# A change to a kernel

A Trainium2 kernel in raw Bass. Each change is traced through the code before it is run; then its result is given, and at the end why.

## The inputs

The reference program's inputs, by name, type and shape:

~~~text
L0_attn_x: float32 [8, 512, 128]
L0_attn_ln_gamma: float32 [128]
L0_attn_ln_beta: float32 [128]
L0_attn_W_in: float32 [128, 512]
L0_attn_conv_w: float32 [256, 1, 4]
L0_attn_conv_b: float32 [256]
L0_attn_A_log: float32 [16]
L0_attn_B_mat: float32 [16, 256]
L0_attn_C_mat: float32 [256, 16]
L0_attn_D_vec: float32 [256]
L0_attn_Wd: float32 [256, 256]
L0_attn_bd: float32 [256]
L0_attn_W_out: float32 [256, 128]
L0_ffn_router_w: float32 [128, 8]
L0_ffn_router_b: float32 [8]
L0_ffn_expert_w: float32 [8, 128, 128]
L0_ffn_expert_b: float32 [8, 128]
L1_attn_w_Q: float32 [128, 128]
L1_attn_w_K: float32 [128, 128]
L1_attn_w_V: float32 [128, 128]
L1_ffn_ew: float32 [6, 3]
L1_ffn_act_w: float32 [6]
L1_ffn_We: float32 [20, 128, 128]
L1_ffn_be: float32 [20, 128]
L1_ffn_Wq: float32 [6, 128, 128]
L1_ffn_Wk: float32 [6, 128, 128]
L1_ffn_Wv: float32 [6, 128, 128]
L1_ffn_Wo: float32 [6, 128, 128]
L1_ffn_ln_g: float32 [128]
L1_ffn_ln_b: float32 [128]
~~~

## The kernel

This version passes the check below. Parts that the changes do not touch are left out, as marked.

~~~python
from contextlib import ExitStack
import concourse.bass as bass
from concourse import mybir
F32 = mybir.dt.float32
BF16 = mybir.dt.bfloat16
ACT = mybir.ActivationFunctionType
ALU = mybir.AluOpType
AX = mybir.AxisListType
P = 128
NB = 8
L = 512
D = 128
NT = L // P
DI = 256
NH = DI // P
NS = 16
KC = 4
NE = 8
# ... lines 19 to 22 left out
RING = 4
# ... lines 24 to 27 left out
TWO_ONES = 1.00193786621093750
# ... lines 29 to 32 left out
def need(e, sem, value):
    if isinstance(value, int) and value <= 0:
        return
    e.wait_ge(sem, value)
def build(nc, a):
# ... lines 38 to 41 left out
    x2T_d, x2_d, x3_d = f("x2T_d", (NB, P, L)), f("x2_d", (NB, P, NT * D)), f("x3_d", (NB, P, NT * D))
    nodes_d = f("nodes_d", (NODES * NB, P, L))
    with ExitStack() as ctx:
# ... lines 45 to 63 left out
        w_out = sb("w_out", [P, NH, D])
        woh = sb("woh", [P, NH, D])
# ... lines 66 to 71 left out
        xw = sb("xw", [P, NE * D])
        xb = sb("xb", [NE, D])
        wc = sb("wc", [P, 3, P])
        lngb = sb("lngb", [P, 2, D])
# ... lines 76 to 78 left out
        qst = big[:, 0:8192].bitcast(BF16).rearrange("p (u h n) -> p u h n", u=RING, h=HU)
        kst = big[:, 8192:16384].bitcast(BF16).rearrange("p (u h n) -> p u h n", u=RING, h=HU)
        kst_f = big[:, 8192:16384].rearrange("p (u n) -> p u n", u=RING)
        PT = big[:, 16384:24576].rearrange("p (k h c n) -> p k h c n", k=2, h=GH, c=2)
        wk = big[:, 16384:30720]
        at = sb("at", [P, 15 * 1024])
# ... lines 85 to 91 left out
        q_sb = [cut(L) for _ in range(RING)]
# ... lines 93 to 118 left out
        mv2 = cut2(NT * 2).rearrange("p (t s) -> p t s", t=NT)
        rs2, rs20 = cut2(NT), cut2(NT)
# ... lines 121 to 132 left out
        tg = cutw(NH * L).rearrange("p (h n) -> p h n", h=NH)
# ... lines 134 to 140 left out
        x2w, x2Tw, esum = cutw(L), cutw(L), cutw(L)
# ... lines 142 to 148 left out
        mgT = cutw(L)[0:NE, :]
        sta = cutw(NT * 6).rearrange("p (t s) -> p t s", t=NT)
        mva = cutw(NT * 2).rearrange("p (t s) -> p t s", t=NT)
        mvb = cutw(NT * 2).rearrange("p (t s) -> p t s", t=NT)
        rsa, rsa0, rsb, rsb0 = cutw(NT), cutw(NT), cutw(NT), cutw(NT)
        scaled = [x.rearrange("p h n -> p (h n)").rearrange("p (e d) -> p e d", e=NE) for x in (ab, rl)]
        pk_sb = at[:, 0:NODES * PKC].rearrange("p (c n) -> p c n", c=NODES)
        po_sb = at[:, NODES * PKC:NODES * (PKC + WN)].rearrange("p (c n) -> p c n", c=NODES)
        bv_sb = at[:, NODES * (PKC + WN):NODES * (PKC + WN + 1)]
        wv = lambda c, n: pk_sb[:, c, PK.index(n) * P:(PK.index(n) + 1) * P]
        vec = lambda c, i: pk_sb[:, c, len(PK) * P + i:len(PK) * P + i + 1]
        bx0, bx1 = bank_x[:, 0, :], bank_x[:, 1, :]
        sec = lambda t, h: t[:, h * 512:(h + 1) * 512]
        s_w = sem("weights_in")
        s_id = sem("identity_ready")
        s_c = sem("constants_ready")
        s_w2 = sem("other_weights_in")
        N_W, N_W2 = 7, 9
        block = ctx.enter_context(nc.Block())
        S = {}
        credit = []
        def now(e, name, b, n=1, k=None):
            e.wait_ge(S[name], n * b + (n if k is None else k) + 1)
        def before(e, name, b, n=1):
            e.wait_ge(S[name], n * b + 1)
        def names(prefix, *ns):
            for n in ns:
                S[prefix + n] = sem(prefix + n)
                if prefix in ("a_", "b_"):
                    credit.append(S[prefix + n])
        passed = sem("wait_passed")
        names("p_", "ev", "in", "mm", "out")
        names("a_", "x", "mv", "rs", "rs_link", "hn", "hT_ps", "hT_ev", "win_ps", "xs_ev", "tg", "g_ev", "yh", "th", "xs", "z_ps", "z_ev",
# ... lines 182 to 188 stand in the diff
              "kf_ev", "qf_ev", "q_ev", "v_ev", "ot_ev", "mT_ev", "pv_ev", "cT_ev", "wo_ev", "x3T_ev", "sp", "stk0", "stk1", "stk2",
              "stk3", "m_dma", "s_ps", "red", "nm_ok", "st_ps", "ex", "pv_ps", "store", "link", "pool", "sum", "xlink", "plink",
              "x2in", "x3", "x3out", "mv", "rs", "ones")
        class Kind:
            pass
        UC, U = 2 * NB, 2 * NB + NODES * NB
        QC, QU = UC // RING, U // RING
        U_LAST = (NODES - 1) * NB
        kc, kn = Kind(), Kind()
        kc.node, kc.hd, kc.terms, kc.loads_qk, kc.loads_v = False, 8, TERMS_8, 1, 1
        kn.node, kn.hd, kn.terms, kn.loads_qk, kn.loads_v = True, 16, TERMS_16, 3, 2
        for c in (kc, kn):
            c.R = len(c.terms) * c.hd
            c.R3 = c.R + 3
            c.np_ = HU * c.hd
            c.scale = float(c.hd) ** -0.5
        def at_(c, q, r):
            x = Kind()
            x.q, x.r = q + r // RING, r % RING
            x.u = RING * x.q + x.r
            if isinstance(q, int):
                if not 0 <= x.u < U:
                    return None
                c = kc if x.u < UC else kn
            x.c, x.un = c, x.u - UC
            x.b = 2 * x.q + x.r // 2
            x.half = x.r % 2
            x.turn = x.q - QC * c.node
            return x
        def only(x, node):
            return x if x is not None and x.c.node == node else None
        def units(e, body):
            for r in range(RING):
                body(kc, 0, r)
            with e.Fori(1, QC - 1) as it:
                for r in range(RING):
                    body(kc, it, r)
            for q in (QC - 1, QC):
                for r in range(RING):
                    body(None, q, r)
            with e.Fori(QC + 1, QU - 2) as it:
                for r in range(RING):
                    body(kn, it, r)
            for q in (QU - 2, QU - 1):
                for r in range(RING):
                    body(kn, q, r)
        def final(x):
            if x is None or not isinstance(x.un, int) or x.un < U_LAST:
                return None
            return x.un - U_LAST
        def stacked(x):
            n = 16 * 2 * len(x.c.terms) * (x.turn + 1)
            return n + 16 * 2 * len(kc.terms) * QC if x.c.node else n
# ... lines 242 to 250 left out
        def paced(x, node, first):
            return node if x.c.node else first
# ... lines 253 to 261 left out
        def batch(b):
            return not isinstance(b, int) or 0 <= b < NB
        @block.sync
        def _(sp):
# ... lines 266 to 275 left out
            def when(*waits):
                for x, v in waits:
                    need(sp, x, v)
                    if not isinstance(v, int):
                        sp.sem_inc(passed, 1)
            def tokens(t, i):
                return t[bass.ds(i, 1)].rearrange("o (t p) d -> p (o t) d", p=P)
            def body(b):
                if batch(b):
                    when((S["a_hn"], b + 1))
                    sp.dma_start(xt, tokens(a["x"], b)).then_inc(S["a_x"], 16)
                if isinstance(b, int) and b == 0:
                    weights(first_weights, s_w)
                if isinstance(b, int) and b == 1:
# ... lines 290 to 292 left out
                if batch(b):
                    when((S["a_mb_ev"], b + 2))
                    for t, first in ((0, COL), (1, 0)):
                        sp.dma_start(dB_d[bass.ds(b, 1)][:, :, t, :].rearrange("o n l -> (o n) l"),
                                     dbx[first:first + NS, :]).then_inc(S["a_dB_out"], 16)
# ... lines 298 to 301 left out
            sp.dma_start(hs_d.rearrange("b n l -> (b n) l"), hs).then_inc(S["r_out"], 16)
            sp.wait_ge(S["r_out"], 16)
            def load_qk(x):
                if x is None:
                    return
                t, done = st_qk[x.half], S[f"c_qk{x.half}"]
                when((S["c_kh_ps"], x.u - 1), *[(S["c_qh_ps"], x.un - 1)] * x.c.node)
                if x.c.node:
                    when((S["c_store"], 16 * (x.un + 1)))
                    sp.dma_start(t[:, 0:WA], row(w_d, x.un // NB)[:, 0:WA]).then_inc(done, 16)
                    sp.dma_start(t[:, WA:WA + L], row(nodes_d, x.un)).then_inc(done, 16)
                    sp.dma_start(t[:, WA + L:WA + 2 * L], row(nodes_d, (x.un // 40) * NB + x.un % NB)).then_inc(done, 16)
                else:
                    sp.dma_start(t[:, WA:WA + L], row(x2T_d, x.u // 2)).then_inc(done, 16)
            def load_v(x):
                if x is None:
                    return
                t, done = st_v[x.half], S[f"c_v{x.half}"]
                when((S["c_v_ev"], x.u - 1))
                if x.c.node:
                    when((S["c_store"], 16 * (x.un + 1)))
                    sp.dma_start(t[:, 0:P], row(w_d, x.un // NB)[:, WA:WA + P]).then_inc(done, 16)
                    sp.dma_start(t[:, P:P + L], row(nodes_d, ((x.un // NB + 1) // 2) * NB + x.un % NB)).then_inc(done, 16)
                else:
                    sp.dma_start(t[:, P:P + L], row(x2T_d, x.u // 2)).then_inc(done, 16)
            def load_o(x):
                x = only(x, True)
                if x is None:
                    return
                when((S["c_wo_ev"], x.un - 1))
                sp.dma_start(st_o[x.half], row(w_d, x.un // NB)[:, WA + P:WN]).then_inc(S[f"c_o{x.half}"], 16)
            def stack(x):
                if x is None:
                    return
# ... lines 336 to 341 stand in the diff
                when((S["c_sp"], 2 * x.u + 2))
                for i, (part, _) in enumerate(x.c.terms):
                    sp.dma_start(qst[i * x.c.hd:(i + 1) * x.c.hd, x.r, :, :], q_parts[0:n, part, :]).then_inc(done, 16)
            def store(x):
                x = only(x, True)
                if x is None or final(x) is not None:
                    return
                when((S["c_store"], 16 * (NB + x.un)), (S["c_wo_ev"], x.un + 1))
                sp.dma_start(row(nodes_d, x.un + NB), no_sb).then_inc(S["c_store"], 16)
            def store_x3(x):
                x = only(x, False)
                if x is None or not x.half:
                    return
                when((S["c_store"], 16 * x.b), (S["c_x3T_ev"], x.b + 1))
                sp.dma_start(row(nodes_d, x.b), no_sb).then_inc(S["c_store"], 16)
                sp.dma_start(row(x3_d, x.b), x3s).then_inc(S["c_x3out"], 16)
            def load_x2(x):
                x = only(x, False)
                if x is None or not x.half:
                    return
                when((S["c_x3"], x.b))
                sp.dma_start(x2s, row(x2_d, x.b)).then_inc(S["c_x2in"], 16)
            def load_x3(x):
                j = final(x)
                if j is None:
                    return
                when((S["f_z"], j))
                sp.dma_start(x2s, row(x3_d, j)).then_inc(S["f_x3_in"], 16)
            def store_out(x):
                j = final(x)
                if j is None:
                    return
                when((S["f_y"], j + 1))
                sp.dma_start(tokens(a["out"], j), x3s.rearrange("p (t d) -> p t d", t=NT)).then_inc(S["f_out"], 16)
            def body(b):
                b0, b2 = b - 1, b - 3
                if batch(b0):
                    when((S["b_mv"], b0 + 1))
                    sp.dma_start(xt, tokens(a["x"], b0)).then_inc(S["b_x"], 16)
                if batch(b):
                    when((S["b_c_ps"], 2 * b + 1))
                    sp.dma_start(hsb, row(hs_d, b)).then_inc(S["b_hs"], 16)
                if isinstance(b, int) and b == 1:
                    sp.wait_ge(S["p_ev"], 2)
                    sp.dma_start(w_d.rearrange("c p n -> p c n"), po_sb).then_inc(S["p_out"], 16)
                if isinstance(b, int) and b == NB + 1:
                    sp.wait_ge(S["b_outT"], 16 * (NB - 2) + 1)
                    sp.wait_ge(S["p_out"], 16)
                    load_qk(at_(kc, 0, 0))
# ... lines 391 to 397 stand in the diff
                    sp.dma_start(row(x2_d, b2), x2w).then_inc(S["b_out"], 16)
                    when((S["b_x2T_ev"], b2 + 2))
                    sp.dma_start(row(x2T_d, b2), x2Tw).then_inc(S["b_outT"], 16)
            staged(sp, body, 4)
            sp.wait_ge(S["b_out"], 16 * NB + 1)
            sp.wait_ge(S["b_outT"], 16 * NB + 1)
            load_v(at_(kc, 0, 1))
            load_qk(at_(kc, 0, 2))
            stack(at_(kc, 0, 1))
            load_qk(at_(kc, 0, 3))
            stack(at_(kc, 0, 2))
            def body(c, q, r):
                load_qk(at_(c, q, r + 4))
                load_v(at_(c, q, r + 2))
                load_x2(at_(c, q, r))
                store(at_(c, q, r - 1))
                load_o(at_(c, q, r + 1))
                load_x3(at_(c, q, r - 1))
                store_out(at_(c, q, r - 2))
                stack(at_(c, q, r + 3))
                store_x3(at_(c, q, r - 1))
            units(sp, body)
            load_x3(at_(kn, QU - 1, RING - 1))
            for r in (RING - 2, RING - 1):
                store_out(at_(kn, QU - 1, r))
            sp.wait_ge(S["c_store"], 16 * NODES * NB)
            sp.wait_ge(S["c_x3out"], 16 * NB)
            sp.wait_ge(S["f_out"], 16 * NB)
        @block.gpsimd
        def _(pool):
            for x in credit:
                pool.sem_inc(x, 1)
            pool.memset(ident[:, :], 0.0).then_inc(s_id, 1)
            pool.memset(identb[:, :], 0.0).then_inc(s_id, 1)
# ... lines 432 to 444 left out
            pool.wait_ge(s_c, 7 + NE)
            def rstd(mv_, t0, t1, eps, ready, link, done):
                pool.wait_ge(*ready)
                pool.tensor_tensor(t0, mv_[:, :, 1], eps, ALU.add).then_inc(link[0], 1)
                pool.wait_ge(*link)
                pool.tensor_tensor(t1, t0, half[:, :], ALU.pow).then_inc(done, 1)
            with pool.Fori(0, NB) as b:
                rstd(mva, rsa0, rsa, eps_ln[:, :], (S["a_mv"], b + 2), (S["a_rs_link"], b + 2), S["a_rs"])
            def in_parts(src, dst, base, done, n):
                pool.tensor_copy(dst[:, 0, :], src).then_inc(S["c_pool"], 1)
                need(pool, S["c_pool"], base + 1)
                pool.tensor_tensor(src, src, dst[:, 0, :], ALU.subtract).then_inc(S["c_pool"], 1)
                need(pool, S["c_pool"], base + 2)
                pool.sem_inc(passed, 1)
                pool.tensor_copy(dst[:, 1, :], src).then_inc(S["c_pool"], 1)
                need(pool, S["c_pool"], base + 3)
                pool.tensor_tensor(dst[:, 2, :], src, dst[:, 1, :], ALU.subtract).then_inc(done, n)
            def split(x):
                if x is None:
                    return
                base = 3 * UC + 6 * x.un if x.c.node else 3 * x.u
                before_ = at_(x.c, x.q, x.r - 1)
                if before_ is not None:
                    need(pool, S[f"c_stk{before_.r}"], stacked(before_))
                need(pool, S["c_kf_ev"], x.u + 1)
                pool.sem_inc(passed, 1)
                in_parts(kf, kp_, base, S["c_sp"], 1 if x.c.node else 2)
                if x.c.node:
                    need(pool, S["c_qf_ev"], x.un + 1)
                    pool.sem_inc(passed, 1)
                    in_parts(qf, qp, base + 3, S["c_sp"], 1)
            def residual_rstd(x):
                x = only(x, False)
# ... lines 478 to 512 stand in the diff
            z3, x33 = (t.rearrange("p (t d) -> p t d", t=NT) for t in (zn, x2s))
            def final_sum(x):
                j = final(x)
                if j is None:
                    return
                rstd(mv, rs0, rs, eps_node[:, :], (S["f_mv"], j + 1), (S["f_rs_link"], j + 1), S["f_rs"])
                need(pool, S["f_x3_in"], 16 * (j + 1))
                pool.tensor_tensor(x33, x33, b3, ALU.add).then_inc(S["f_plink"], 1)
                need(pool, S["f_nm"], j + 1)
                pool.tensor_tensor(z3, z3, g3, ALU.mult).then_inc(S["f_plink"], 1)
                need(pool, S["f_plink"], 2 * j + 2)
                pool.tensor_tensor(zn, zn, x2s, ALU.add).then_inc(S["f_z"], 1)
            def final_rstd(x):
                j = final(x)
                if j is None:
                    return
                rstd(mv2, rs20, rs2, eps_ln[:, :], (S["f_mv2"], j + 1), (S["f_rs2_link"], j + 1), S["f_rs2"])
            def body(c, q, r):
                residual_rstd(at_(c, q, r - 1))
                final_sum(at_(c, q, r - 1))
                split(at_(c, q, r + 3))
                final_rstd(at_(c, q, r - 1))
            units(pool, body)
            end = at_(kn, QU - 1, RING - 1)
            final_sum(end)
            final_rstd(end)
        @block.scalar
        def _(act):
            act.wait_ge(s_w, 16 * N_W)
            act.wait_ge(s_c, 7 + NE)
            act.activation(aneg[:, 0:1], alog[:, :], ACT.Exp).then_inc(S["r_A"], 1)
            act.wait_ge(S["r_A"], 1)
            act.activation(aneg[:, 1:2], aneg[:, 0:1], ACT.Copy, scale=-1.0).then_inc(S["r_A"], 1)
            def body(b):
                b0, b1, b2 = b, b - 1, b - 2
                if batch(b0):
                    now(act, "a_hT_ps", b0)
                    before(act, "a_win_ps", b0)
                    act.activation(hT, bank_m[:, :], ACT.Identity, bias=gb[:, 1:2], scale=gb[:, 0:1]).then_inc(S["a_hT_ev"], 1)
                if batch(b2):
                    now(act, "a_z_ev", b2, NH)
                    before(act, "a_sp", b2)
# ... lines 555 to 559 left out
                if batch(b1):
                    now(act, "a_yh", b1)
                    now(act, "a_g_ev", b1)
                    act.activation(tg, yh, ACT.Tanh).then_inc(S["a_th"], 1)
                if batch(b0):
                    now(act, "a_win_ps", b0)
                    before(act, "a_yh", b0)
                    act.activation(cbuf[:, :, KC:KC + L], bx0.rearrange("p (h n) -> p h n", h=NH), ACT.Copy).then_inc(S["a_xs_ev"], 1)
                    before(act, "a_xs", b0)
                    act.activation(tg, bx1.rearrange("p (h n) -> p h n", h=NH), ACT.Tanh, scale=0.5).then_inc(S["a_tg"], 1)
                if batch(b2):
                    now(act, "a_mb_ps", b2)
                    before(act, "a_dB_out", b2, 32)
# ... lines 573 to 578 left out
            def ev_qT(x):
# ... lines 580 to 583 left out
                need(act, S["c_wo_ev"], x.un - RING + 1)
                act.activation(q_sb[x.r], bank_m[:, :], ACT.Identity, bias=st_qk[x.half][:, 3 * P:3 * P + 1]).then_inc(S["c_q_ev"], 1)
            def ev_kh(x):
# ... lines 587 to 589 left out
                if x.c.node:
                    need(act, S["c_sp"], 2 * x.u - 1)
                    act.activation(kf, bank_m[:, :], ACT.Identity, bias=st_qk[x.half][:, 3 * P + 1:WA]).then_inc(S["c_kf_ev"], 1)
                else:
                    need(act, S["c_sp"], 2 * x.u)
                    act.activation(kf, bank_m[:, :], ACT.Copy).then_inc(S["c_kf_ev"], 1)
            def ev_qh(x):
# ... lines 597 to 600 left out
                need(act, S["c_sp"], 2 * x.u)
# ... lines 602 to 619 left out
                if x is None:
                    return
                G = 2 * x.u + k
                need(act, S["c_pv_ps"], 2 * G + 2)
                need(act, S["c_ot_ps"], G)
                act.activation(ot_sb, bank_o[:, :], ACT.Copy).then_inc(S["c_pv_ev"], 1)
            def ev_cT(x):
                x = only(x, True)
                if x is None:
                    return
                need(act, S["c_cT_ps"], x.un + 1)
                need(act, S["c_wo_ps"], x.un)
                act.activation(ctxT, bank_m[:, :], ACT.Copy).then_inc(S["c_cT_ev"], 1)
            def ev_x3T(x):
                x = only(x, False)
                if x is None or not x.half:
                    return
                need(act, S["c_x3T_ps"], x.b + 1)
                need(act, S["c_store"], 16 * x.b)
                act.activation(no_sb, bank_m[:, :], ACT.Copy).then_inc(S["c_x3T_ev"], 1)
            def ev_final(x):
                j = final(x)
                if j is None:
                    return
                need(act, S["f_tT_ps"], j + 1)
                need(act, S["f_nm"], j)
                act.activation(nT, bank_m[:, :], ACT.Copy).then_inc(S["f_tT_ev"], 1)
            def exp(x, k, i):
                G = 2 * x.u + k
                kp, h = i // GH, i % GH
                need(act, S["c_st_ps"], 8 * G + i + 1)
                if h == 0:
                    need(act, S["c_pv_ps"], 2 * (G - 1) + kp + 1)
                act.activation(PT[:, kp, h, :, :], bank_x[:, i % 2, :].rearrange("p (c n) -> p c n", c=2),
# ... lines 654 to 665 stand in the diff
            def body(b):
                b1, b2 = b - 1, b - 2
                if batch(b1):
                    now(act, "b_xT_ps", b1)
                    before(act, "b_e_ps", b1, NT)
                    act.activation(hT, bank_m[:, :], ACT.Copy).then_inc(S["b_xT_ev"], 1)
                if batch(b2):
                    scale(b2, NT - 1)
                if batch(b1):
                    now(act, "b_lg", b1)
                    before(act, "b_mg", b1)
                    for t in range(NT):
                        act.activation(lge[:, t, :], lg[:, t, :], ACT.Exp, bias=nmx[:, t:t + 1],
                                       accum_out=sm[:, t:t + 1]).then_inc(S["b_ex"], 1)
                    now(act, "b_mg", b1)
                    scale(b1, 0)
                    now(act, "b_mgT_ps", b1)
                    before(act, "b_yb_ps", b1)
                    act.activation(mgT, bank_m[0:NE, :], ACT.Copy).then_inc(S["b_mgT_ev"], 1)
                    scale(b1, 1)
                if batch(b2):
                    now(act, "b_x2T_ps", b2)
                    before(act, "b_outT", b2, 16)
                    act.activation(x2Tw, bank_m[:, :], ACT.Copy).then_inc(S["b_x2T_ev"], 1)
                if batch(b1):
                    scale(b1, 2)
                if isinstance(b, int) and b == NB:
                    ev_kh(at_(kc, 0, 0))
            staged(act, body, 3)
            ev_v(at_(kc, 0, 0))
            ev_kh(at_(kc, 0, 1))
            ev_m(at_(kc, 0, 0), 0)
            ev_kh(at_(kc, 0, 2))
            def body(c, q, r):
# ... lines 700 to 724 left out
            end = at_(kn, QU - 1, RING - 1)
# ... lines 726 to 729 left out
        def _(pe):
# ... lines 731 to 733 left out
            def body(b):
                b0, b1, b2 = b, b - 1, b - 2
                if batch(b0):
                    now(pe, "a_hn", b0)
                    before(pe, "a_hT_ev", b0)
# ... lines 739 to 742 left out
                    before(pe, "a_xs_ev", b0)
                    before(pe, "a_g_ev", b0)
# ... lines 745 to 747 left out
                if batch(b2):
                    now(pe, "a_sp", b2)
                    before(pe, "a_mb_ev", b2)
# ... lines 751 to 754 left out
                if batch(b1):
                    now(pe, "a_xs", b1)
                    before(pe, "a_z_ev", b1, NH)
# ... lines 758 to 904 left out
            def experts(b, t):
                need(pe, S["b_sc"], NT * b + t)
# ... lines 907 to 912 left out
            def body(b):
# ... lines 914 to 920 left out
                if batch(b0):
                    now(pe, "b_hs", b0, 16)
                    before(pe, "b_y", b0)
# ... lines 924 to 933 left out
                    experts(b1, 0)
                    experts(b1, 1)
                if batch(b1):
                    now(pe, "b_mg", b1)
                    for t in range(NT):
                        mm = pe.transpose(bank_m[0:NE, t * P:(t + 1) * P], lgm[:, t, :], ident[:, :])
                    mm.then_inc(S["b_mgT_ps"], 1)
                if batch(b0):
                    now(pe, "b_y", b0)
                    before(pe, "b_mv", b0)
                    for t in range(NT):
                        for k in range(NH):
                            mm = pe.matmul(bank_o[:, t * P:(t + 1) * P], yh[:, k, t * P:(t + 1) * P], woh[:, k, :],
                                           start=(k == 0), stop=(k == NH - 1))
                    mm.then_inc(S["b_yo_ps"], 1)
                if batch(b1):
                    experts(b1, 2)
                    now(pe, "b_mgT_ev", b1)
                    for t in range(NT):
                        mm = pe.matmul(bank_s[:, 0, t * P:(t + 1) * P], mgT[:, t * P:(t + 1) * P], xb[:, :], start=True, stop=True)
                    mm.then_inc(S["b_yb_ps"], 1)
                if batch(b2):
                    now(pe, "b_x2", b2)
                    if isinstance(b, int) and b == NB + 1:
                        misc(S["b_x2T_ev"], NB + 1)
                    else:
                        before(pe, "b_x2T_ev", b2)
                    for t in range(NT):
                        mm = pe.transpose(bank_m[:, t * P:(t + 1) * P], x2w[:, t * P:(t + 1) * P], ident[:, :])
                    mm.then_inc(S["b_x2T_ps"], 1)
                if batch(b1):
                    experts(b1, 3)
                if isinstance(b, int) and b == NB:
# ... lines 967 to 973 stand in the diff
                scores(at_(kc, 0, 0), 0, n)
            maxima(at_(kc, 0, 0), 0)
            for n in range(12):
                scores(at_(kc, 0, 0), 1, n)
            proj_kh(at_(kc, 0, 2))
            def ring_reader(c, q):
                return (S["c_qf_ev"], RING * q + 3 - UC) if c.node else (S["c_ot_ev"], 2 * RING * q - 1)
            def body(c, q, r):
                x, last, ahead = at_(c, q, r), at_(c, q, r - 1), at_(c, q, r + 3)
                in_loop = not isinstance(q, int)
                if in_loop and r == 0:
                    reader[0] = ring_reader(c, q)
                steps = paced(x, 2, 4)
                for k in range(2):
                    for i in range(8):
                        one, two = led(c, q, r, k, i)
                        scores(*one)
                        scoresT(x, k, i)
                        scores(*two)
                        if i == paced(x, 5, 4):
                            maxima(*led_group(c, q, r, k))
                        output(*((last, 1) if k == 0 else (x, 0)), 1, i, steps)
                        output(x, k, 0, i - 4, steps)
                        if i == paced(x, 3, 5):
                            turn(*((last, 1) if k == 0 else (x, 0)))
                        if k == 0:
                            if i == paced(x, 2, 7):
                                value(at_(c, q, r + 1))
                            if i == 6:
                                turn_ctx(last)
                            if i == 7:
                                out_proj(last)
                        else:
# ... lines 1007 to 1016 left out
                if in_loop and r == RING - 1:
                    reader[0] = ring_reader(c, QU - 2 if c.node else QC - 1)
            units(pe, body)
            end = at_(kn, QU - 1, RING - 1)
# ... lines 1021 to 1027 left out
        def _(dve):
# ... lines 1029 to 1032 left out
            def stats(src, st_, mv_, link, base, done):
                for t in range(NT):
                    dve.bn_stats(st_[:, t, :], src[:, t * D:(t + 1) * D]).then_inc(link, 1)
# ... lines 1036 to 1040 left out
            def normalise(dst, src, mv_, rs_, done):
                for t in range(NT):
                    i = dve.tensor_scalar(dst[:, t * D:(t + 1) * D], src[:, t * D:(t + 1) * D], mv_[:, t, 0:1], rs_[:, t:t + 1],
                                          ALU.subtract, ALU.mult)
                i.then_inc(done, 1)
# ... lines 1046 to 1060 left out
            def body(b):
                b0, b1, b2 = b - 1, b - 2, b - 3
                if batch(b1):
                    now(dve, "a_xs_ev", b1)
                    before(dve, "a_xs", b1)
                    taps(Links("a_link2", NH * KC - 1, b1))
                if batch(b2):
                    now(dve, "a_ln", b2)
                    dve.scalar_tensor_tensor(rl, rl, 0.0, ab, ALU.max, ALU.add).then_inc(S["a_sp"], 1)
                if batch(b):
                    now(dve, "a_x", b, 16)
                    before(dve, "a_hn", b)
                    stats(xtf, sta, mva, S["a_link"], NT * b + 1, S["a_mv"])
                if batch(b1):
                    now(dve, "a_th", b1)
                    now(dve, "a_yh", b1)
                    dve.scalar_tensor_tensor(halves(xs_all, b1), flat(tg), 1.0, flat(yh), ALU.add, ALU.mult).then_inc(S["a_xs"], 1)
                if batch(b):
                    now(dve, "a_rs", b)
                    before(dve, "a_hT_ps", b)
                    normalise(hn, xtf, mva, rsa, S["a_hn"])
                if batch(b0):
                    now(dve, "a_tg", b0)
                    dve.scalar_tensor_tensor(halves(sg_all, b0), flat(tg), 1.0, bx1, ALU.add, ALU.mult).then_inc(S["a_g_ev"], 1)
                if batch(b1):
                    now(dve, "a_z_ps", b1)
                    before(dve, "a_mb_ps", b1)
                    for h in range(NH):
                        dve.tensor_scalar(rl[:, h, :], bank_s[:, h, :], cv[:, h, KC + 2:KC + 3], None, ALU.add).then_inc(S["a_z_ev"], 1)
            def taps(v):
                for j in range(KC):
                    for h in range(NH):
                        if j == 0:
                            i = dve.tensor_scalar(yh[:, h, :], cbuf[:, h, KC:KC + L], cvh[:, h, KC - 1:KC], cvh[:, h, KC:KC + 1],
                                                  ALU.mult, ALU.add)
                        else:
                            v.wait(1)
                            i = dve.scalar_tensor_tensor(yh[:, h, :], cbuf[:, h, KC - j:KC - j + L],
                                                         cvh[:, h, KC - 1 - j:KC - j], yh[:, h, :], ALU.mult, ALU.add)
# ... lines 1100 to 1107 left out
            dve.wait_ge(S["r_bx"], 1)
            dve.tensor_tensor_scan(hs, hn, hT, 0.0, ALU.mult, ALU.add).then_inc(S["r_hs"], 1)
            dve.wait_ge(S["p_mm"], 1)
            dve.wait_ge(s_w2, 16 * N_W2)
            for c in range(NODES):
                po = po_sb[:, c, :]
                dve.tensor_scalar(po[:, 0:P], wv(c, "WeQ"), vec(c, 3), None, ALU.mult)
                dve.tensor_copy(po[:, P:2 * P], wv(c, "WqP"))
                dve.tensor_scalar(po[:, 2 * P:3 * P], bx0[:, c * P:(c + 1) * P], vec(c, 4), None, ALU.mult)
                dve.tensor_scalar(po[:, 3 * P:3 * P + 1], vec(c, 0), vec(c, 3), None, ALU.mult)
                dve.tensor_scalar(po[:, 3 * P + 1:WA], bank_s[:, 0, c:c + 1], vec(c, 4), None, ALU.mult)
                dve.tensor_scalar(po[:, WA:WA + P], bx1[:, c * P:(c + 1) * P], vec(c, 5), None, ALU.mult)
                dve.tensor_scalar(bv_sb[:, c:c + 1], bank_s[:, 0, NODES + c:NODES + c + 1], vec(c, 5), None, ALU.mult)
                i = dve.tensor_scalar(po[:, WA + P:WA + 2 * P], wv(c, "Wo"), vec(c, 6), None, ALU.mult)
            i.then_inc(S["p_ev"], 1)
            dve.wait_ge(S["p_mm"], 2)
            dve.tensor_copy(po_sb[:, :, WN - 1], bank_o[:, 0:NODES]).then_inc(S["p_ev"], 1)
            def body(b):
                b0, b1, b2 = b, b - 1, b - 2
                A, B, C = Links("b_link", 2 + 1 + NT, b0), Links("b_link2", 7, b1), Links("b_link3", 1 + NT, b2)
                if batch(b1):
                    now(dve, "b_lg_ps", b1)
                    B.count(dve.tensor_tensor(lg, bank_m[:, 0:NT * NE].rearrange("p (t e) -> p t e", t=NT),
                                              rb[:, :].unsqueeze(1).broadcast_to([P, NT, NE]), ALU.add))
                    B.wait()
                    B.count(dve.tensor_reduce(mx, lg, AX.X, ALU.max))
                    B.wait()
                    dve.tensor_scalar(nmx, mx, -1.0, None, ALU.mult).then_inc(S["b_lg"], 1)
                if batch(b0):
                    with_d(b0, 0, A)
                if batch(b2):
                    expert_sum(b2, NT - 1)
                if batch(b1):
                    before(dve, "b_mgT_ps", b1)
# ... lines 1142 to 1149 stand in the diff
                    B.wait()
                    B.count(dve.tensor_tensor(lgm, lgm, rank[:, :].unsqueeze(1).broadcast_to([P, NT, NE]), ALU.mult))
                    B.wait()
                    B.count(dve.tensor_reduce(fm, lgm, AX.X, ALU.max))
                    B.wait()
                    B.count(dve.tensor_tensor(lgm, lgm, fm.unsqueeze(2).broadcast_to([P, NT, NE]), ALU.is_equal))
                    now(dve, "b_ex", b1, NT)
                    B.count(dve.reciprocal(mx, sm))
                    B.wait()
                    dve.tensor_tensor(lgm, lgm, mx.unsqueeze(2).broadcast_to([P, NT, NE]), ALU.mult).then_inc(S["b_mg"], 1)
                if batch(b0):
                    with_d(b0, 1, A)
                    A.wait()
                    dve.tensor_tensor(flat(yh), flat(yh), halves(sg_all, b0), ALU.mult).then_inc(S["b_y"], 1)
# ... lines 1164 to 1174 stand in the diff
                    before(dve, "b_x1", b0)
# ... lines 1176 to 1182 stand in the diff
                if batch(b0):
                    now(dve, "b_rs", b0)
# ... lines 1185 to 1197 stand in the diff
                    return
                need(dve, S["c_s_ps"], 16 * (2 * x.u + k) + n + 1)
                dve.tensor_reduce(nm[:, k, n:n + 1], bank_s[:, n % 2, :], AX.X, ALU.max, negate=True).then_inc(S["c_red"], 1)
            def parts(x, k, step):
                if x is None:
                    return
                G = 2 * x.u + k
                if step == 0:
                    need(dve, S["c_red"], 16 * G + 16)
                    need(dve, S["c_mT_ps"], G)
                    dve.tensor_copy(mp[:, 0:16], nm[:, k, :]).then_inc(S["c_link"], 1)
                else:
                    need(dve, S["c_link"], 3 * G + step)
                if step == 1:
                    dve.tensor_tensor(mr, nm[:, k, :], mp[:, 0:16], ALU.subtract).then_inc(S["c_link"], 1)
                if step == 2:
                    dve.tensor_copy(mp[:, 16:32], mr).then_inc(S["c_link"], 1)
                if step == 3:
                    dve.tensor_tensor(mp[:, 32:48], mr, mp[:, 16:32], ALU.subtract).then_inc(S["c_nm_ok"], 1)
            o4 = bank_m[:, :].rearrange("p (t h m) -> p t h m", t=NT, h=GH)
            def divide(x, k, step):
                if x is None:
                    return
                G = 2 * x.u + k
                w = GH * x.c.hd
                if step == 0:
                    need(dve, S["c_ot_ps"], G + 1)
                    dve.reciprocal(rec, o4[:, :, :, x.c.hd]).then_inc(S["c_sum"], 1)
                    return
                if x.c.node and k == 0:
                    need(dve, S["c_cT_ps"], x.un)
                first = k * w if x.c.node else x.half * 2 * w + k * w
                dst = ctx_sb.rearrange("p (t m) -> p t m", t=NT)[:, :, first:first + w]
                need(dve, S["c_sum"], G + 1)
                dve.tensor_tensor(dst.rearrange("p t (h m) -> p t h m", h=GH), o4[:, :, :, 0:x.c.hd],
                                  rec.unsqueeze(3).broadcast_to([P, NT, GH, x.c.hd]), ALU.mult).then_inc(S["c_ot_ev"], 1)
            def node_out(x):
# ... lines 1235 to 1242 left out
                dve.scalar_tensor_tensor(no_sb, bank_m[:, :], st_o[x.half][:, P:P + 1], q_sb[x.r], ALU.add, ALU.add).then_inc(S["c_wo_ev"], 1)
            def residual(x, step):
# ... lines 1245 to 1247 left out
                if step == 0:
                    need(dve, S["c_x2in"], 16 * x.b + 16)
                    need(dve, S["c_ot_ev"], 4 * x.b + 4)
                    dve.tensor_tensor(ctx_sb, ctx_sb, x2s, ALU.add).then_inc(S["c_xlink"], 1)
# ... lines 1252 to 1254 left out
                if step == 2:
# ... lines 1256 to 1258 left out
                    normalise(x3s, ctx_sb, mv, rs, S["c_x3"])
            def final_norm(x, step):
# ... lines 1261 to 1266 left out
                if step == 1:
                    need(dve, S["f_rs"], j + 1)
                    need(dve, S["f_y"], j)
                    normalise(zn, nT, mv, rs, S["f_nm"])
                if step == 2:
                    need(dve, S["f_z"], j + 1)
                    stats(zn, stt2, mv2, S["f_link2"], NT * j, S["f_mv2"])
                if step == 3:
                    need(dve, S["f_rs2"], j + 1)
                    need(dve, S["f_out"], 16 * j)
                    normalise(x3s, zn, mv2, rs2, S["f_y"])
            for n in range(16):
                reduce(at_(kc, 0, 0), 0, n)
            for step in range(4):
                parts(at_(kc, 0, 0), 0, step)
            for n in range(12):
                reduce(at_(kc, 0, 0), 1, n)
# ... lines 1284 to 1308 left out
            end, last = at_(kn, QU - 1, RING - 1), at_(kn, QU - 1, RING - 2)
# ... lines 1310 to 1316 left out
def kernel(**inputs):
# ... lines 1318 to 1331 left out
    pk, first = [], 0
    We, be = i["L1_ffn_We"], i["L1_ffn_be"]
    for c in range(NODES):
        n = min(c + 1, 5)
        eq, ek, ev = first + n - 1, first, first + n // 2
        first += n
# ... lines 1338 to 1341 left out
    arrays = {
# ... lines 1343 to 1346 left out
        "xw": i["L0_ffn_expert_w"].transpose(1, 0, 2).reshape(D, NE * D), "xb": i["L0_ffn_expert_b"],
# ... lines 1348 to 1353 left out
    a["out"] = nc.dram_tensor("out_x", (NB, L, D), F32, kind="ExternalOutput").ap()
# ... lines 1355 to 1357 left out
~~~

## The check

Each version is built for the chip and then run in the instruction-level simulator with its race detector on. The run must end, and the outputs must be finite and agree with the reference within bounds. A version can fail by a data race, a semaphore race, a deadlock, NaN or inf, wrong values, a read of memory that it has not written, or a refusal by the build. The simulator fills memory that was never written with NaN and refuses most reads of bytes that still belong to an earlier tile.

## Change 1, to the kernel above

~~~diff
--- before.py
+++ after.py
@@ -182,7 +182,7 @@
               "ab", "ln", "sp", "mb_ps", "mb_ev", "dB_out", "link", "link2")
         names("r_", "A", "bx", "dA", "hs", "in", "out")
         names("b_", "x", "hs", "c_ps", "y", "yo_ps", "mv", "rs", "rs_link", "x1", "xT_ps", "xT_ev", "lg_ps", "lg", "ex", "mg", "mgT_ps",
-              "mgT_ev", "yb_ps", "acc", "e_ps", "sc", "red", "red3", "halved", "mv2", "rs2", "rs2_link", "x2", "x2T_ps", "x2T_ev", "out", "outT",
+              "mgT_ev", "yb_ps", "acc", "e_ps", "sc", "red", "mv2", "rs2", "rs2_link", "x2", "x2T_ps", "x2T_ev", "out", "outT",
               "link", "link2", "link3")
         names("f_", "x3_in", "tT_ps", "tT_ev", "mv", "rs", "rs_link", "nm", "z", "mv2", "rs2", "rs2_link", "y", "out", "link", "link2", "plink")
         names("c_", "qk0", "qk1", "v0", "v1", "o0", "o1", "kh_ps", "qh_ps", "qT_ps", "v_ps", "ot_ps", "mT_ps", "wo_ps", "cT_ps", "x3T_ps",
@@ -336,6 +336,8 @@
                 n = x.c.np_
                 done = S[f"c_stk{x.r}"]
                 k_parts, q_parts = (kp_, qp) if x.c.node else (kp_[0:n], kp_[n:2 * n])
+                if isinstance(x.u, int) and x.u < RING:
+                    when((S["c_ones"], x.u + 1))
                 when((S["c_ex"], 16 * (x.u - RING + 1)), (S["c_sp"], 2 * x.u + 1))
                 for i, (_, part) in enumerate(x.c.terms):
                     sp.dma_start(kst[i * x.c.hd:(i + 1) * x.c.hd, x.r, :, :], k_parts[0:n, part, :]).then_inc(done, 16)
@@ -391,7 +393,6 @@
                     load_qk(at_(kc, 0, 1))
                     load_v(at_(kc, 0, 0))
                 if isinstance(b, int) and b == NB + 2:
-                    sp.wait_ge(S["c_ones"], RING)
                     stack(at_(kc, 0, 0))
                 if batch(b2):
                     when((S["b_x2"], b2 + 2))
@@ -478,35 +479,23 @@
                 if x is None or not x.half:
                     return
                 rstd(mv, rs0, rs, eps_ln[:, :], (S["c_mv"], x.b + 1), (S["c_plink"], x.b + 1), S["c_rs"])
-            def halve(b, t):
-                now(pool, "b_sc", b, NT, t + 1)
-                x, first = scaled[t % 2], 2 * (NT - 1) * b + 2 * t + 1
-                pool.tensor_tensor(x[:, 0:4, :], x[:, 0:4, :], x[:, 4:8, :], ALU.add).then_inc(S["b_halved"], 1)
-                pool.wait_ge(S["b_halved"], first + 1)
-                pool.tensor_tensor(x[:, 0:2, :], x[:, 0:2, :], x[:, 2:4, :], ALU.add).then_inc(S["b_halved"], 1)
-                pool.wait_ge(S["b_halved"], first + 2)
-                pool.tensor_tensor(esum[:, t * D:(t + 1) * D], x[:, 0, :], x[:, 1, :], ALU.add).then_inc(S["b_red"], 1)
+            def ones(r):
+                pool.memset(kst_f[64:P, r, :], TWO_ONES).then_inc(S["c_ones"], 1)
+                pool.wait_ge(S["c_ones"], r + 1)
             def body(b):
                 b2 = b - 2
                 if batch(b2):
                     rstd(mvb, rsb0, rsb, eps_ln[:, :], (S["b_mv2"], b2 + 2), (S["b_rs2_link"], b2 + 2), S["b_rs2"])
-                b1 = b - 1
-                if batch(b1):
-                    need(pool, S["b_link3"], (1 + NT) * (b1 - 1) + 2)
-                    halve(b1, 0)
                 if batch(b):
                     rstd(mva, rsa0, rsa, eps_ln[:, :], (S["b_mv"], b + 2), (S["b_rs_link"], b + 2), S["b_rs"])
-                if batch(b1):
-                    for t in range(1, NT - 1):
-                        halve(b1, t)
                 if isinstance(b, int) and b == NB:
                     pool.wait_ge(S["b_y"], NB + 1)
-                    pool.wait_ge(S["b_red"], (NT - 1) * NB + 1)
-                    for r in range(RING):
-                        pool.memset(kst_f[64:P, r, :], TWO_ONES).then_inc(S["c_ones"], 1)
-                        pool.wait_ge(S["c_ones"], r + 1)
-                    split(at_(kc, 0, 0))
+                    pool.wait_ge(S["b_rs2"], NB)
+                    ones(0)
             staged(pool, body, 3)
+            split(at_(kc, 0, 0))
+            for r in range(1, RING):
+                ones(r)
             split(at_(kc, 0, 1))
             split(at_(kc, 0, 2))
             g3, b3 = (lngb[:, j, :].unsqueeze(1).broadcast_to([P, NT, D]) for j in range(2))
@@ -654,12 +643,7 @@
                                ACT.Exp, scale=x.c.scale).then_inc(S["c_ex"], 1)
             def scale(b, t):
                 now(act, "b_e_ps", b, NT, t + 1)
-                if t == 0:
-                    before(act, "b_red", b, NT - 1)
-                elif t == 1:
-                    before(act, "b_red3", b)
-                else:
-                    now(act, "b_red", b, NT - 1, t - 1)
+                need(act, S["b_red"], NT * b + t)
                 for e_ in range(NE):
                     i = act.activation(scaled[t % 2][:, e_, :], bank_x[:, t % 2, e_ * D:(e_ + 1) * D], ACT.Identity, scale=lgm[:, t, e_:e_ + 1])
                 i.then_inc(S["b_sc"], 1)
@@ -967,7 +951,6 @@
                     reader[0] = (S["b_x2T_ev"], NB)
                     proj_kh(at_(kc, 0, 0))
             staged(pe, body, 3)
-            pe.wait_ge(S["c_ones"], RING)
             value(at_(kc, 0, 0))
             proj_kh(at_(kc, 0, 1))
             for n in range(16):
@@ -1142,8 +1125,7 @@
                     before(dve, "b_sc", b1, NT)
                     B.count(dve.tensor_tensor(lgm, lg, mx.unsqueeze(2).broadcast_to([P, NT, NE]), ALU.is_equal))
                 if batch(b2):
-                    now(dve, "b_red", b2, NT - 1)
-                    now(dve, "b_red3", b2)
+                    now(dve, "b_red", b2, NT)
                     now(dve, "b_acc", b2)
                     C.count(dve.tensor_tensor(tg[:, 1, :], tg[:, 1, :], esum, ALU.add))
                 if batch(b1):
@@ -1164,11 +1146,8 @@
                 if batch(b2):
                     C.wait()
                     stats(tg[:, 1, :], sta, mvb, C.sem, C.base(), S["b_mv2"])
-                if batch(b2):
-                    now(dve, "b_rs2", b2)
-                    before(dve, "b_x2T_ps", b2)
-                    before(dve, "b_out", b2, 16)
-                    normalise(x2w, tg[:, 1, :], mvb, rsb, S["b_x2"])
+                if batch(b1):
+                    expert_sum(b1, 0)
                 if batch(b0):
                     now(dve, "b_x", b0, 16)
                     now(dve, "b_yo_ps", b0)
@@ -1176,7 +1155,13 @@
                     A.count(dve.scalar_tensor_tensor(tg[:, 0, :], xtf, 2.0, bank_o[:, :], ALU.mult, ALU.add))
                     A.wait()
                     stats(tg[:, 0, :], sta, mva, A.sem, A.base(), S["b_mv"])
-                if batch(b1):
+                if batch(b2):
+                    now(dve, "b_rs2", b2)
+                    before(dve, "b_x2T_ps", b2)
+                    before(dve, "b_out", b2, 16)
+                    normalise(x2w, tg[:, 1, :], mvb, rsb, S["b_x2"])
+                if batch(b1):
+                    expert_sum(b1, 1)
                     now(dve, "b_yb_ps", b1)
                     before(dve, "b_x2", b1)
                     dve.tensor_tensor(tg[:, 1, :], bank_s[:, 0, :], hn, ALU.add).then_inc(S["b_acc"], 1)
@@ -1185,13 +1170,15 @@
                     before(dve, "b_xT_ps", b0)
                     before(dve, "b_acc", b0)
                     normalise(hn, tg[:, 0, :], mva, rsa, S["b_x1"])
-            def expert_sum(b, t):
-                now(dve, "b_sc", b, NT, t + 1)
-                dve.tensor_reduce(esum[:, t * D:(t + 1) * D], scaled[t % 2].rearrange("p e d -> p d e"), AX.X, ALU.add).then_inc(S["b_red3"], 1)
+                if batch(b1):
+                    expert_sum(b1, 2)
             def with_d(b, h, A):
                 now(dve, "b_c_ps", b, 2, h + 1)
                 A.count(dve.scalar_tensor_tensor(yh[:, h, :], xs_all[:, bass.ds((b * NH + h) * L, L)], cv[:, h, KC + 1:KC + 2],
                                                  bank_s[:, h, :], ALU.mult, ALU.add))
+            def expert_sum(b, t):
+                now(dve, "b_sc", b, NT, t + 1)
+                dve.tensor_reduce(esum[:, t * D:(t + 1) * D], scaled[t % 2].rearrange("p e d -> p d e"), AX.X, ALU.add).then_inc(S["b_red"], 1)
             staged(dve, body, 3)
             def reduce(x, k, n):
                 if x is None:
~~~

### Trace

1. The hunks, in order.
- Names: `b_red3` and `b_halved` go.
- `stack`: a wait on `c_ones` ≥ x.u+1 for integer x.u < 4.
- Sync b-body: the `c_ones` ≥ 4 wait goes.
- Pool: `halve` and its waits go, and `ones(r)` is added. At b = 8 the `b_red` wait becomes `b_rs2` ≥ 8 and only `ones(0)` runs. `split(0,0)` and `ones(1..3)` move behind `staged`. Touches `kst_f`, `scaled`, `esum`.
- ACT `scale`: one wait, `b_red` ≥ 4b+t.
- PE: `pe.wait_ge(S["c_ones"], RING)` goes.
- DVE: `now(dve, "b_red", b2, NT)`. `normalise(x2w…)` moves behind the `mva` stats. `expert_sum` runs for t = 0..3 and increments `b_red`.

2. Counting `b_red`. It starts at credit 1 and gains 4 per batch. DVE order is (b,0), (b,1), (b,2) in body b+1 and (b,3) in body b+2, so after item j = 4b+t the value is j+2. `scale(b,t)` overwrites `scaled[t % 2]`, last read by item j−2, which leaves the value at j. The wait 4b+t equals j. For (0,0) the wait of 0 is skipped, (0,1) waits 1 (credit), (0,2) waits 2 (reduce (0,0)), (3,1) waits 13, and (7,3) waits 31, reached by reduce (7,1). `now(dve, "b_red", b2, NT)` waits 4·b2+5, the value after (b2,3). The final value is 33, equal to the last wait. One engine increments, and the counts agree.

3. `esum`. Does `expert_sum(b1, 0)` overwrite `esum[:, 0:128]` before the add `tg[:, 1, :] + esum` of b2 has read it? The removed pool wait on `b_link3` guarded this. `C.count(...)` on the add is followed by `C.wait()` ahead of `stats`, and `expert_sum(b1, 0)` comes after that on DVE. `C.wait()` closes it.

4. Deadlock in the b-phase? `expert_sum(b1,0)` needs `b_sc` from `scale(b1,0)`, which needs `b_mg`, issued earlier in the same DVE body. `expert_sum(b1,1)` needs `scale(b1,1)`, behind ACT's `mgT` copy. That copy needs PE's `b_mgT_ps`, which needs `b_mg`. `expert_sum(b1,2)` needs `scale(b1,2)`, behind `now(act, "b_x2T_ps", b2)`. PE's transpose waits `b_x2`, and the moved `normalise(x2w…)` still precedes `expert_sum(b1,1)`. PE's `experts(b1,2)` waits `b_sc` ≥ 4b+2, which is scale (b,0). Pool runs `rstd(mvb)` and then `rstd(mva)`, fed by `b_mv2` and then `b_mv` in DVE order. No cycle forms.

5. The moved `normalise` reads `tg[:, 1, :]`, `mvb`, `rsb` and writes `x2w`. `b_acc` overwrites `tg[:, 1, :]` after `before(dve, "b_x2", b1)`, which waits b1+1 = b2+2, the value after this normalise. `mvb` is rewritten in the next body, behind that same wait. Both `stats` calls share `sta` and now have only `expert_sum(b1,0)` and the `tg[:, 0, :]` op between them. The lines of `stats` that read `sta` (1036 to 1040) are left out. `now(dve, "b_yo_ps", b0)` orders nothing on `sta`: PE's `before(pe, "b_mv", b0)` covers only the previous batch's `mva` stats. This is a write-after-read on one in-order engine, with `A.wait()` on the `tg[:, 0, :]` op between.

6. What does `ones(r)` overwrite? `kst_f[64:P, r, :]` covers `big` columns 8192+2048r onward, and ones(0) covers 8192..10239. The work buffers come from `cutw`, apparently cut from `wk = big[:, 16384:30720]`, outside that range. `xs_all` and `sg_all` are the likely tenants of the lower part, but their definitions are left out. `b_y` ≥ 9 is reached by the `sg_all` multiply of batch 7, which follows `A.wait()` on both `with_d` reads of `xs_all`. That wait is kept, so the memsets remain behind the last readers.

7. The dropped `b_red` wait before `split(0,0)`. It was 3·8+1 = 25, pool's own halves through batch 7, implying ACT's `scale(7,2)`. `split` writes `kp_` and `kf`, whose placement is left out. The new position is after `staged`, so after body 9's `rstd(mvb)` on `b_mv2` ≥ 9. That follows DVE's `now("b_red", 7, NT)` = 33, so all scales and reduces of batch 7 are complete. The new order is stronger than the old. `ones(0)` alone loses that order; it keeps `b_y` ≥ 9 and gains `b_rs2` ≥ 8, pool's own batch-6 result, which is reachable: credit 1 plus batches 0..6.

8. Memset against the stack DMA. `stack(x)` writes `kst` rows up to R of slot r, which may overlap rows 64..127. Slot 0 is stacked at b = NB+2 with x.u = 0 and waits `c_ones` ≥ 1. Slots 1 and 2 are stacked after `staged` with waits 2 and 3. Slot 3 is stacked by `body(kc, 0, 0)` through `at_(c, 0, 3)`, with integer u = 3 and wait 4. Inside `Fori`, x.u is not an integer and the wait is skipped, correctly, since u ≥ 7 there. `c_ones` has no credit and each memset is followed by pool's wait for r+1, so value r+1 means slots 0..r are filled.

9. PE without the `c_ones` wait. Scores read `kst` slot r. The scores lines are left out, but they must wait on `c_stk{r}` to see the DMA data. That DMA is issued after SP's `c_ones` ≥ r+1, so memset, SP wait, DMA completion and PE wait form a chain. `value` and `proj_kh` draw on `st_v` and `st_qk`. A PE use of slot r without `c_stk` is not visible in the printed lines.

10. Deadlock at the handover? Stack(0,0) needs `c_sp` ≥ 1, now given after pool's `staged`. In SP's body b = 10, `stack(0,0)` precedes the `b_out` and `b_outT` stores of b2 = 7. Pool's body 9 needs `b_mv2` ≥ 9 from DVE body 9, and DVE body 8's normalise of batch 6 needs `b_out` of batch 5, stored in SP body 8. `split(0,0)` needs `c_kf_ev` ≥ 1 from ACT's body 8 and `proj_kh` in PE's body 8. Those need `c_qk0`, loaded in SP body 9 after `b_outT` ≥ 97, which covers batches 0..5. ACT's body 9 waits `b_outT` of batch 6, stored in SP body 9. Nothing here needs the batch-7 stores. `split(0,1)` waits `c_stk0`, which follows `ones(0)` and `split(0,0)`. `ones(1..3)` wait only on pool itself, so the chain runs through.

11. Legality. `tensor_reduce` on the strided SBUF view is the instruction already used for t = 3, on `ab` or `rl` of the same shape. It gives a sum over 8 experts in fp32, differing from the pairwise sums only by rounding. No removed name is referenced in the printed code, and `expert_sum` is defined before `staged(dve, body, 3)`.

12. Weighing. The counts agree, no cycle was found, and `esum` and `scaled` are guarded. The riskiest new access is `ones(r)` on `kst_f` against the stack DMA and PE's reads; `when((S["c_ones"], x.u + 1))` in `stack` closes it. Residual doubt lies in `sta` (step 5) and in the unprinted layout under `kst_f` and the unprinted PE waits. The forecast is a pass.

Verdict before the run: it passes the check (chance of passing: 77 in 100).

### Result

The version failed with a data race.

~~~text
RaceCondition: Serialization hazard (Pool instruction with Q7 core 4 writing SBUF partitions 64-79 then Pool instruction with Q7 core 0 writing SBUF partitions 64-79): the earlier instruction is Pool instruction #85 and engine Pool is only synchronized with Pool instructions through #84 when the current instruction issues; two Q7 cores both reading, or both writing, the same 16 SBUF partitions at the same time can corrupt data and hang the Pool engine (seen on trn2 hardware). Make the Pool engine wait for the earlier instruction's completion before it issues the current one.
Earlier instruction:
I-1663 :  PL TensorTensor out=[dt.bfloat16@at_set+17424:[[30720, 128], [1, 512]]] in=[dt.float32@at_set+6920:[[15360, 128], [1, 512]], dt.bfloat16@at_set+16912:[[30720, 128], [1, 512]]] op=AluOpType.subtract  update:S[c_sp]+=2
Current instruction:
I-1664 :  PL Memset out=[dt.float32@big_set+1976320:[[30720, 64], [1, 2048]]] mode=Const constant=1065369472  update:S[c_ones]++1
~~~

## Trying a fix

The earlier instruction, I-1663 (Pool #85), is the last subtraction of `in_parts` in `split(at_(kc, 0, 0))`, with `c_sp` += 2. The current one, I-1664, is `ones(1)`: 1976320 = 64·30720 + 10240, and column 10240 is 8192 + 2048. The Q7 cores count from an operand's start partition, so core 4 of the subtraction and core 0 of the memset both write partitions 64-79. `in_parts` waits only for its first three results, which leaves Pool synchronized through #84. The change set this off by placing `for r in range(1, RING)` directly behind the split. The repair has to supply Pool's wait for `c_sp` ≥ 2 before that loop. `ones(0)` is already guarded by `b_rs2` ≥ 8, and each `ones(r)` waits for its own memset.

~~~diff
--- before.py
+++ after.py
@@ -495,4 +495,5 @@
             staged(pool, body, 3)
             split(at_(kc, 0, 0))
+            pool.wait_ge(S["c_sp"], 2)
             for r in range(1, RING):
                 ones(r)
~~~

`c_sp` has no credit, and the first split adds exactly 2, so the wait holds Pool until instruction #85 has finished. Pool's later increments follow the wait, and the value depends on no later Pool work, so neither a semaphore race nor a deadlock appears. The existing wait inside `ones` protects the next split. A second fault may remain in the reuse of `sta` or in PE waits that are left out, but a pass is more likely. Chance of passing: 85 in 100.

The patched version passed the check.

The run confirms that Pool's wait for `c_sp` ≥ 2 removes the reported race and that no second fault showed; the patched version was not run on a chip. The patch cures the fault. It gives up the overlap between the last subtraction of the first split and `ones(1)`, and keeps every part of the change. The doubt about `sta` did not turn into a failure, and no further place to mend shows in the printed code.

## Why change 1 failed

The rule comes from the message: two Q7 cores must not both read, or both write, the same 16 SBUF partitions at once. Here both instructions write, and to different tensors.

Before the change, the memsets stood ahead of `split`, behind the wait for `b_red` ≥ 25 on pool's own last `halve`, and their `c_ones` waits followed them.

The Trainium skill, "GPSIMD Engine Reference", says consecutive Pool instructions are no barrier between cores. The message reports corruption and hangs on trn2; a chip was not run.

The trace in hindsight. No step compared `ones(1)` with the Pool instruction directly before it. Step 10 came closest: "`ones(1..3)` wait only on pool itself, so the chain runs through." That checked for deadlock only, and it passed over the fact that the wait in `ones` follows the memset. Steps 6, 8 and 9 looked only at accesses to the bytes under `kst_f`; none asked whether two neighbouring Pool instructions on different tensors need an order.

The printed code held the clue. `pool.wait_ge(S["b_rs2"], NB)` before `ones(0)` waits for pool's own last instruction, 1 + 7 = 8, whose output `rsb` comes from `cutw` and so apparently shares no bytes with the memset. Step 7 called it "reachable" without asking its purpose. `ones(1)` had no such wait after `split`.

Step 12's "closes it" leaves out the Pool instruction before `ones(1)`, so it named the wrong access as the riskiest. For the stack DMA and PE's reads nothing contradicts it, since the patched version keeps that same wait in `stack` and adds none on PE. The semaphore counts recount correctly. The pass of the patched version settles nothing about the chip.

To carry over. When a Pool compute instruction is moved behind another whose operand starts at a different partition, such as a memset on `[64:P]` behind a full-width subtraction, count the cores from each start partition. If two different cores would both read, or both write, the same 16 partitions, check that Pool has waited for the earlier instruction's completion before the later one issues, even if the two touch different tensors. The same holds for any earlier Pool instruction that may still be running.
